# A change to a kernel

A Trainium2 kernel in raw Bass. Each change is traced through the code before it is run; then its result is given, and at the end why.

## The kernel

This version passes the check below. Parts that the changes do not touch are left out, as marked.

~~~python
import numpy as np
import concourse.bass as bass
from concourse import mybir
from concourse.alu_op_type import AluOpType as ALU
from contextlib import ExitStack
F32 = mybir.dt.float32
F32R = mybir.dt.float32r
BF16 = mybir.dt.bfloat16
U32 = mybir.dt.uint32
ACT = mybir.ActivationFunctionType
AX = mybir.AxisListType
P = 128
NB, LEN, DM = 2, 4096, 256
STEPS = LEN // P
TILES = NB * STEPS
TOK = NB * LEN
KD = DM // P
DI, NH, HD, NS = 512, 8, 64, 128
CONV = DI + 2 * NS
CT = CONV // P
TAPS = 4
HALO = TAPS - 1
KI = DI // P
ZA = DI // 2 - NH
EPS = 1e-5
NE, TOPK, CAP = 64, 8, 128
FI, FS = 128, 512
ROW = DM + NE
NEVER = -3.0e38
HALF = P // 2
BOUND, GRID, BURIED = 128.0, 12288.0, 32768.0
def is_number(j):
    return isinstance(j, int)
def plain(v):
    return v.bitcast(F32)
def follows(step):
    return not is_number(step) or step > 0
def build(nc, x_d, w_in_d, conv_w_d, conv_b_d, dt_bias_d, a_log_d, d_d, norm_w_d, w_out_d,
          gate_d, sgate_d, sgu_d, sdown_d, egu_d, edown_d, out_d):
    tokens_d = nc.dram_tensor("token_table", (TOK + CAP, ROW), F32, kind="Internal").ap()
    routed_d = nc.dram_tensor("routed_sum", (TOK + CAP, DM), F32, kind="Internal").ap()
    counts_d = nc.dram_tensor("count_table", ((TILES + 1) * NE, P), F32, kind="Internal").ap()
    shared_d = nc.dram_tensor("shared_rows", (STEPS // 4, P, NB * DM), F32, kind="Internal").ap()
    xnt_d = nc.dram_tensor("normed_transposed", (STEPS, P, KD * NB * P), F32, kind="Internal").ap()
    ctx = ExitStack()
    with ctx:
        def sb(name, shape, dt=F32):
            return ctx.enter_context(nc.sbuf_tensor(name, shape, dt))
        phase = []
        def sem(name):
            if not phase:
                phase.append(ExitStack())
            phase.append(phase[0].enter_context(nc.semaphore(name)))
            return phase[-1]
        def end_phase():
            numbers = sorted(s.num for s in phase[1:])
            starts = [n for n in numbers if n - 1 not in numbers]
            with nc.Block() as block:
                @block.sync
                def _(eng):
                    for n in starts:
                        end = n
                        while end in numbers:
                            end += 1
                        eng.sem_clear(range(n, end))
            phase.pop(0).close()
            phase.clear()
        def sems(name, n=2):
            return [sem(f"{name}{k}") for k in range(n)]
        x_all = sb("x_all", [P, NB, STEPS, DM])
        counts = sb("counts", [P, P])
        ends = sb("ends", [P, STEPS])
        wsgu_hi, wsgu_lo = (sb(f"wsgu_{part}", [P, KD, 2 * FS], F32R) for part in ("hi", "lo"))
        wsdown_hi, wsdown_lo = (sb(f"wsdown_{part}", [P, FS // P, DM], F32R) for part in ("hi", "lo"))
        shared_tanh = sb("shared_tanh", [P, NB, STEPS])
        identity = sb("identity", [P, P])
        upto = sb("upto", [P, P])
        beyond = sb("beyond", [P, P])
        ones = sb("ones", [P, P])
        upto_bf = sb("upto_bf", [P, P], BF16)
        identity_bf = sb("identity_bf", [P, P], BF16)
        later_bf = sb("later_bf", [P, P], BF16)
        count_now = sb("count_now", [P, 1])
        minus_half = sb("minus_half", [P, NB])
        bank = [ctx.enter_context(nc.psum_tensor(f"bank{k}", [P, 512], F32)) for k in range(6)]
        bank_s = ctx.enter_context(nc.psum_tensor("bank_s", [P, 2, 512], F32))
        bank += [bank_s[:, k, :] for k in range(2)]
        memory = ExitStack()
        arena = [memory.enter_context(nc.sbuf_tensor("mamba_arena", [P, 21250], F32)), 0]
        def view(*shape):
            n = int(np.prod(shape))
            v = arena[0][:, arena[1]:arena[1] + n]
            arena[1] += n
            assert arena[1] <= arena[0].shape[1], arena[1]
            names = "abcd"[:len(shape)]
            if len(shape) > 1:
                v = v.rearrange(f"p ({' '.join(names)}) -> p {' '.join(names)}",
                                **{k: s for k, s in zip(names[1:], shape[1:])})
            return v
# ... lines 100 to 112 left out
        gate_z = view(NB, DI)
        decay = view(NB, NH, P)
        cb_b = view(2, NB, P)
        cb, b_tok = cb_b[:, 0], cb_b[:, 1]
        x_tok = view(NB, NH, HD)
        xdt = view(NB, NH, HD)
        xw = view(NB, NH, HD)
        y = view(NB, NH, HD)
        yt = view(NB, KI, P)
        state = view(NB, NH, HD)
        o_norm = view(NB, DM)
        x2_norm = view(NB, DM)
        x2t = view(KD, NB, P)
        weights = view(NB, NE)
        squares = view(DI)
        decays = view(3, NB, NH)
        st_x, st_o, st_2 = view(NB, 6), view(NB, 6), view(NB, 6)
        mv_x, mv_o, mv_2 = view(NB, 2), view(NB, 2), view(NB, 2)
# ... lines 131 to 143 left out
        chosen = memory.enter_context(nc.sbuf_tensor("chosen", [P, NB, NE], BF16))
        def part(name, *shape):
            return memory.enter_context(nc.sbuf_tensor(name, [P, *shape], F32R))
        E_IN = 2 * DI + 2 * NS + NH
        w_in_hi, w_in_lo = part("w_in_hi", KD, E_IN), part("w_in_lo", KD, E_IN)
        xnt_hi, xnt_lo = part("xnt_hi", KD, NB, HALO + P), part("xnt_lo", KD, NB, HALO + P)
        run_moving = part("run_moving", NH, P)
        run_fixed = part("run_fixed", NB, P)
        head_of = memory.enter_context(nc.sbuf_tensor("head_of", [P, NH], F32))
        run_t = memory.enter_context(nc.sbuf_tensor("run_t", [P, P], F32))
        run_parts = memory.enter_context(nc.sbuf_tensor("run_parts", [P, 2, NB, 2, 2 * NH], F32))
        a_all = memory.enter_context(nc.sbuf_tensor("a_all", [P, 6 * NH], F32))
# ... lines 156 to 160 left out
        zeros = memory.enter_context(nc.sbuf_tensor("zeros", [P, ROW], F32))
# ... lines 162 to 169 left out
        with nc.Block() as block:
            @block.gpsimd
            def _(pool):
                for m, v in ((identity, 0.0), (upto, 1.0), (beyond, 1.0), (ones, 1.0), (minus_half, -0.5)):
                    nc.gpsimd.memset(m[:, :], v).then_inc(s_mem, 1)
                pool.wait_ge(s_mem, 5)
                nc.gpsimd.affine_select(out=identity[:, :], in_=identity[:, :], compare_op=ALU.not_equal,
                                        fill=1.0, base=0, pattern=[[-1, P]], channel_multiplier=1).then_inc(s_sel, 1)
                nc.gpsimd.affine_select(out=upto[:, :], in_=upto[:, :], compare_op=ALU.is_ge,
                                        fill=0.0, base=0, pattern=[[1, P]], channel_multiplier=-1).then_inc(s_sel, 1)
                nc.gpsimd.affine_select(out=beyond[:, :], in_=beyond[:, :], compare_op=ALU.is_gt,
                                        fill=0.0, base=0, pattern=[[-1, P]], channel_multiplier=1).then_inc(s_sel, 1)
            @block.vector
            def _(dve):
                nc.vector.memset(zeros[:, :], 0.0)
                for half_of in (xnt_hi, xnt_lo):
                    nc.vector.memset(plain(half_of[:, :, :, 0:HALO]), 0.0)
                nc.vector.memset(state, 0.0)
                nc.vector.memset(count_now[:, :], 0.0)
                dve.wait_ge(s_sel, 3)
                nc.vector.tensor_copy(upto_bf[:, :], upto[:, :])
                nc.vector.tensor_copy(identity_bf[:, :], identity[:, :])
                nc.vector.tensor_scalar(later_bf[:, :], beyond[:, :], -BURIED, None, ALU.mult)
                nc.vector.tensor_reduce(head_of[:, :], identity[:, :].rearrange("p (m h) -> p h m", h=NH), AX.X,
                                        ALU.add).then_inc(s_head, 1)
                nc.vector.memset(plain(run_fixed[:, :, :]), 0.0).then_inc(s_head, 1)
                dve.wait_ge(s_head, 2)
                for b in range(NB):
                    nc.vector.tensor_copy(run_fixed[32 * b:32 * b + 32, b, :], ones[32 * b:32 * b + 32, :])
                nc.vector.tensor_scalar(run_moving[HALF:P, :, :], head_of[HALF:P, :].unsqueeze(2).broadcast_to([HALF, NH, P]),
                                        -1.0, None, ALU.mult)
                dve.wait_ge(s_wraw, 16 * 8)
                nc.vector.tensor_copy(w_gate[:, :, NE], w_sgate)
                for k in range(KI):
                    nc.vector.tensor_scalar(w_out[:, k, :], w_out[:, k, :], norm_w[:, k, :], None, ALU.mult)
                dve.wait_ge(s_high, 1)
                nc.vector.tensor_tensor(w_in_lo[:, :, :], w_in_raw, plain(w_in_hi[:, :, :]), ALU.subtract)
# ... lines 207 to 209 left out
            def _(act):
                act.wait_ge(s_wraw, 16 * 8)
                nc.scalar.activation(a_neg, a_neg, ACT.Exp).then_inc(s_alog, 1)
                act.wait_ge(s_wload, 16 * 4)
                nc.scalar.activation(w_in_hi[:, :, :], w_in_raw, ACT.Copy).then_inc(s_high, 1)
            @block.sync
            def _(sp_):
                sp_.dma_start(w_out, w_out_d.rearrange("(k p) m -> p k m", p=P)).then_inc(s_wraw, 16)
                sp_.dma_start(norm_w, norm_w_d.rearrange("p (k one) -> p k one", one=1)).then_inc(s_wraw, 16)
                sp_.dma_start(conv_w, conv_w_d).then_inc(s_wraw, 16)
                sp_.dma_start(conv_b, conv_b_d.rearrange("p (c one) -> p c one", one=1)).then_inc(s_wraw, 16)
                for b in range(NB):
                    sp_.dma_start(a_neg[:, b, :], a_log_d.partition_broadcast(P)).then_inc(s_wraw, 16)
                    sp_.dma_start(dt_bias[:, b, :], dt_bias_d.partition_broadcast(P)).then_inc(s_wload, 16)
                sp_.dma_start(d_skip, d_d.partition_broadcast(P)).then_inc(s_wraw, 16)
                sp_.dma_start(w_in_raw, w_in_d.rearrange("(k p) e -> p k e", p=P)).then_inc(s_wload, 16)
                sp_.dma_start(w_gate[:, :, 0:NE], gate_d.rearrange("(k p) e -> p k e", p=P)).then_inc(s_wload, 16)
                sp_.dma_start(w_sgate, sgate_d).then_inc(s_wraw, 16)
        def of_step(t, j):
            if is_number(j):
                return t[:, :, j]
            if len(t.shape) == 3:
                return t[:, :, bass.ds(j, 1)].rearrange("p b o -> p (b o)")
            return t[:, :, bass.ds(j, 1), :].rearrange("p b o d -> p b (o d)")
# ... lines 234 to 261 left out
        run_high = sem("run_high")
        run_split = sem("run_split")
        run_turned = sem("run_turned")
        run_kept, run_spread = sem("run_kept"), sem("run_spread")
        projected0, projected1, projected2, projected3, projected4, projected5 = sem("projected0"), sem("projected1"), sem("projected2"), sem("projected3"), sem("projected4"), sem("projected5")
        newest0, newest2 = sem("newest0"), sem("newest2")
        tap0_0 = sem("tap0_0")
        tap1_0, tap1_1, tap0_2, tap1_2 = sem("tap1_0"), sem("tap1_1"), sem("tap0_2"), sem("tap1_2")
        conv_ready0, conv_ready1, conv_ready2 = sem("conv_ready0"), sem("conv_ready1"), sem("conv_ready2")
        xc_ready = sem("xc_ready")
        bc_ready = sem("bc_ready")
        gate_ready1, gate_ready0 = sem("gate_ready1"), sem("gate_ready0")
        cb_done = sem("cb_done")
        cb_ready = sem("cb_ready")
        x_turned0, x_turned1 = sem("x_turned0"), sem("x_turned1")
        x_tok_ready0, x_tok_ready1 = sem("x_tok_ready0"), sem("x_tok_ready1")
        xdt_ready0 = sem("xdt_ready0")
        xw_ready0, xw_ready1 = sem("xw_ready0"), sem("xw_ready1")
        skip_ready0, skip_ready1 = sem("skip_ready0"), sem("skip_ready1")
        seg_done0, seg_done1 = sem("seg_done0"), sem("seg_done1")
        exp_ready0, exp_ready1 = sem("exp_ready0"), sem("exp_ready1")
        mix_ready0, mix_ready1 = sem("mix_ready0"), sem("mix_ready1")
        read_done0, read_done1 = sem("read_done0"), sem("read_done1")
        inter_ready0 = sem("inter_ready0")
        state_decayed0 = sem("state_decayed0")
        state_ready0, state_ready1 = sem("state_ready0"), sem("state_ready1")
        intra_done0, intra_done1 = sem("intra_done0"), sem("intra_done1")
        skip_added0, skip_added1 = sem("skip_added0"), sem("skip_added1")
        y_sum0, y_sum1 = sem("y_sum0"), sem("y_sum1")
        y_ready0, y_ready1 = sem("y_ready0"), sem("y_ready1")
        y_turned0, y_turned1 = sem("y_turned0"), sem("y_turned1")
        yt_ready0, yt_ready1 = sem("yt_ready0"), sem("yt_ready1")
        update_done1 = sem("update_done1")
        squares_ready1 = sem("squares_ready1")
        out_done1 = sem("out_done1")
        eps_ready = sem("eps_ready")
        o_stats = sem("o_stats")
        o_mean = sem("o_mean")
        o_var = sem("o_var")
# ... lines 301 to 333 left out
        def real(j):
            return not is_number(j) or 0 <= j < STEPS
        def shared_piece(gate_up, down, c):
            return gate_up[:, c // 2, (c % 2) * FS:(c % 2 + 1) * FS] if c < 4 else down[:, 2 * (c - 4):2 * (c - 4) + 2, :].rearrange("p k d -> p (k d)")
        def draining(i):
            return is_number(i) and i >= STEPS
        def flat(v):
            return v.rearrange("p h d -> p (h d)")
        def per_head(v):
            return v.unsqueeze(2).broadcast_to([P, NH, HD])
        def pipeline(eng, iteration):
            for i in range(DEPTH_1 + 2):
                iteration(i)
            with eng.Fori(DEPTH_1 + 2, STEPS - AHEAD) as i:
                iteration(i)
            for i in range(STEPS - AHEAD, STEPS + DEPTH_1):
                iteration(i)
        with nc.Block() as block:
            @block.sync
            def _(eng):
                def load(j):
                    eng.dma_start(of_step(x_all, j),
                                  x_d[:, bass.ds(j * P, P), :].rearrange("b p d -> p b d")).then_inc(x_loaded, 16)
# ... lines 357 to 362 left out
                eng.dma_start(routed_d.rearrange("(p a) d -> p a d", p=P),
                              zeros[:, 0:DM].unsqueeze(1).broadcast_to([P, rows, DM])).then_inc(tables_zeroed, 16)
                eng.dma_start(tokens_d[TOK:TOK + CAP, :], zeros[:, :]).then_inc(tables_zeroed, 16)
                def iteration(i):
# ... lines 367 to 397 left out
            def _(eng):
                def transpose(out, in_):
                    return nc.tensor.transpose(out, in_, identity[:, :])
                def terms(x, w):
                    return [(n, k, x[i], w[j]) for n, (k, i, j) in
                            enumerate((k, i, j) for k in range(KD) for i, j in ((0, 0), (0, 1), (1, 0)))]
                xnt, w_in, LAST = (xnt_hi, xnt_lo), (w_in_hi, w_in_lo), 3 * KD - 1
                def iteration(i):
                    j0, j1, j2, j3, j4 = i, i - 1, i - 2, i - 3, i - 4
                    if real(j1):
                        if is_number(j1) and real(j1):
                            eng.wait_ge(cb_ready, j1 + 1)
                        eng.wait_ge(xw_ready0, j1 + 1)
                        if real(j1 - 4):
# ... lines 412 to 429 left out
                        last.then_inc(logits_done, 1)
                    if real(j0):
                        eng.wait_ge(x_normed, j0 + 1)
                        for b in range(NB):
                            for k in range(KD):
                                last = transpose(bank[3][:, (k * NB + b) * P:(k * NB + b + 1) * P], x_norm[:, b, k * P:(k + 1) * P])
                        last.then_inc(xn_turned, 1)
                    if real(j1):
                        eng.wait_ge(mix_ready0, j1 + 1)
                        for h in range(NH):
                            last = nc.tensor.matmul(bank[5][:, h * HD:(h + 1) * HD], decay[:, 0, h, :], xdt[:, 0, h, :], start=True, stop=True)
                        last.then_inc(intra_done0, 1)
                    if real(j1):
                        for q in range(2):
                            nc.tensor.matmul(bank_s[:, q, :], run_fixed[:, 1, :], run_moving[:, 4 * q:4 * q + 4, :].rearrange("p h t -> p (h t)"),
                                             start=True, stop=False)
                            last = nc.tensor.matmul(bank_s[:, q, :], identity_bf[:, :], later_bf[:, :].unsqueeze(1).broadcast_to([P, 4, P]),
                                                    start=False, stop=True)
                        last.then_inc(seg_done1, 1)
                    if real(j0):
                        eng.wait_ge(xnt_ready, j0 + 1)
                        for n, k, x, w in terms(xnt, w_in):
                            last = nc.tensor.matmul(bank[2][:, 0:NB * (HALO + P)], w[:, k, DI + NH + 1 * P:DI + NH + 2 * P], x[:, k].rearrange("p b t -> p (b t)"),
                                                    start=n == 0, stop=n == LAST)
                        last.then_inc(projected1, 1)
                    if real(j0):
                        if real(j0 - 4):
                            eng.wait_ge(logit_ready, j0 - 3)
                        for n, k, x, w in terms(xnt, w_in):
                            last = nc.tensor.matmul(bank[4][:, 0:NB * (HALO + P)], w[:, k, DI + NH + 0 * P:DI + NH + 1 * P], x[:, k].rearrange("p b t -> p (b t)"),
                                                    start=n == 0, stop=n == LAST)
                        last.then_inc(projected0, 1)
# ... lines 462 to 473 left out
                    if real(j0):
                        if real(j0 - 1):
                            eng.wait_ge(mix_ready1, j0)
                        for n, k, x, w in terms(xnt, w_in):
                            last = nc.tensor.matmul(bank[6][:, 0:NB * (HALO + P)], w[:, k, DI + NH + 2 * P:DI + NH + 3 * P], x[:, k].rearrange("p b t -> p (b t)"),
# ... lines 479 to 500 left out
                    if real(j1):
                        if is_number(j1) and real(j1):
                            eng.wait_ge(mix_ready1, j1 + 1)
                        for h in range(NH):
                            last = nc.tensor.matmul(bank[2][:, h * HD:(h + 1) * HD], decay[:, 1, h, :], xdt[:, 1, h, :], start=True, stop=True)
                        last.then_inc(intra_done1, 1)
                    if real(j0):
                        if real(j0 - 1):
                            eng.wait_ge(yt_ready0, j0)
                        eng.wait_ge(a_split, j0 + 1)
                        nc.tensor.matmul(bank[4][:, 0:6 * NH], upto[:, :], a_all[:, :], start=True, stop=True)
                        for q, mask in enumerate((beyond, ones)):
                            last = nc.tensor.matmul(bank[4][:, (q + 3) * NB * NH:(q + 4) * NB * NH], mask[:, :], a_all[:, 4 * NH:6 * NH], start=True, stop=True)
                        last.then_inc(sums_done, 1)
# ... lines 515 to 565 left out
                        for c in range(KI):
                            last = transpose(bank[2][:, c * P:(c + 1) * P], xbc[:, c, 1, :])
                        last.then_inc(x_turned1, 1)
                    if real(j0):
                        eng.wait_ge(bc_ready, j0 + 1)
                        for b in range(NB):
                            nc.tensor.matmul(bank[3][:, b * P:(b + 1) * P], xbc[:, 4, b, :], xbc[:, 5, b, :], start=True, stop=True)
                        for b in range(NB):
                            last = transpose(bank[3][:, (NB + b) * P:(NB + b + 1) * P], xbc[:, 4, b, :])
                        last.then_inc(cb_done, 1)
                    if real(j0):
                        eng.wait_ge(x_tok_ready0, j0 + 1)
                        eng.wait_ge(run_spread, j0 + 1)
                        for q in range(2):
                            nc.tensor.matmul(bank_s[:, q, :], run_fixed[:, 0, :], run_moving[:, 4 * q:4 * q + 4, :].rearrange("p h t -> p (h t)"),
                                             start=True, stop=False)
                            last = nc.tensor.matmul(bank_s[:, q, :], identity_bf[:, :], later_bf[:, :].unsqueeze(1).broadcast_to([P, 4, P]),
                                                    start=False, stop=True)
                        last.then_inc(seg_done0, 1)
                    if real(j0):
                        if real(j0 - 1):
                            eng.wait_ge(state_ready1, j0)
                        nc.tensor.matmul(bank[4][:, :], xbc[:, 5, 0, :], flat(state[:, 0]), start=True, stop=True).then_inc(read_done0, 1)
                    if real(j3):
                        if real(j3 + 3):
                            eng.wait_ge(cb_ready, j3 + 4)
                        for b in range(NB):
                            for k in range(KD):
                                last = transpose(bank[3][:, (k * NB + b) * P:(k * NB + b + 1) * P], x2_norm[:, b, k * P:(k + 1) * P])
                        last.then_inc(x2_turned, 1)
                    if real(j0):
                        if real(j0 - 1):
                            eng.wait_ge(yt_ready1, j0)
                        nc.tensor.matmul(bank[5][:, :], xbc[:, 5, 1, :], flat(state[:, 1]), start=True, stop=True).then_inc(read_done1, 1)
                pipeline(eng, iteration)
            @block.scalar
            def _(eng):
                def copy(out, in_):
                    return nc.scalar.activation(out, in_, ACT.Copy)
                def normalise(out, x, shift, scale):
                    for b in range(NB):
                        last = nc.scalar.activation(out[:, b, :], x[b], ACT.Identity, bias=shift[:, b:b + 1], scale=scale[:, b:b + 1])
                    return last
                def iteration(i):
# ... lines 610 to 612 left out
                    if real(j1):
                        eng.wait_ge(seg_done0, j1 + 1)
                        both = bank_s[:, :, :].rearrange("p q f -> p (q f)")
                        nc.scalar.activation(both, both, ACT.Exp).then_inc(exp_ready0, 1)
                    if real(j4):
# ... lines 618 to 638 left out
                    if real(j1):
                        eng.wait_ge(seg_done1, j1 + 1)
                        both = bank_s[:, :, :].rearrange("p q f -> p (q f)")
                        nc.scalar.activation(both, both, ACT.Exp).then_inc(exp_ready1, 1)
                    if real(j0):
# ... lines 644 to 682 left out
                        eng.wait_ge(y_turned0, j1 + 1)
                        copy(yt[:, 0].rearrange("p c t -> p (c t)"), bank[4][:, :]).then_inc(yt_ready0, 1)
                    if real(j2):
                        if is_number(j2) and real(j2):
                            eng.wait_ge(o_shift, j2 + 1)
                        normalise(o_norm, [bank[0][:, b * DM:(b + 1) * DM] for b in range(NB)], shift_o, rs_o).then_inc(o_applied, 1)
                    if real(j4):
                        eng.wait_ge(max_ready, j4 + 1)
                        for b in range(NB):
                            last = nc.scalar.activation(expd[:, b, :], logit[:, b, 0:NE], ACT.Exp, bias=neg_max[:, b:b + 1])
                        last.then_inc(expd_ready, 1)
                    if real(j0):
                        if is_number(j0) and real(j0 - 1):
                            eng.wait_ge(xw_ready1, j0)
                        eng.wait_ge(sums_done, j0 + 1)
                        nc.scalar.activation(decays.rearrange("p q b h -> p (q b h)"), bank[4][:, 4 * NH:10 * NH], ACT.Exp).then_inc(decays_ready, 1)
                    if not draining(i):
                        nc.scalar.preload_act_table_set("silu_and_others")
                    if real(j0):
                        eng.wait_ge(z_projected1, j0 + 1)
                        nc.scalar.activation(gate_z[:, 0, ZA:DI], bank[0][:, 0:DI - ZA], ACT.Silu).then_inc(gate_ready1, 1)
                    if real(j0):
                        eng.wait_ge(run_turned, j0 + 1)
                        if real(j0 - 1):
                            eng.wait_ge(run_spread, j0)
                        copy(run_t[0:HALF, :], bank[2][0:HALF, 0:P]).then_inc(run_kept, 1)
                        for b in range(NB):
                            rows = slice(HALF + 32 * b, HALF + 32 * b + 32)
                            copy(run_fixed[rows, b, :], bank[2][rows, 0:P])
                    if real(j0):
                        if real(j0 - 1):
# ... lines 714 to 730 left out
                    if real(j0):
                        eng.wait_ge(cb_done, j0 + 1)
                        copy(cb_b.rearrange("p q b t -> p (q b t)"), bank[3][:, :]).then_inc(cb_ready, 1)
                    if real(j1):
                        if is_number(j1) and real(j1):
# ... lines 736 to 749 left out
            def _(eng):
                def tt(out, a, b, op):
                    return nc.vector.tensor_tensor(out, a, b, op)
                def iteration(i):
# ... lines 754 to 766 left out
                    if real(j1):
                        eng.wait_ge(x_tok_ready1, j1 + 1)
                        tt(xdt[:, 1], x_tok[:, 1], per_head(sp["dt"][:, 1, :]), ALU.mult)
                    if real(j5):
                        if is_number(j5) and real(j5):
                            eng.wait_ge(counts_ready, j5 + 1)
                        eng.nop(nofuse=True)
                        nc.vector.tensor_copy(count_now[:, :], counts[:, P - 1:P])
                    if real(j1):
                        eng.wait_ge(read_done0, j1 + 1)
                        tt(y[:, 0], bank[4][:, :].rearrange("p (h d) -> p h d", h=NH), per_head(decays[:, 0, 0, :]), ALU.mult).then_inc(inter_ready0, 1)
                    if real(j0):
                        eng.wait_ge(x_scale, j0 + 1)
                        nc.vector.scalar_tensor_tensor(shift_x, mv_x[:, :, 0], -1.0, rs_x, ALU.mult, ALU.mult).then_inc(x_shift, 1)
                    if real(j1):
                        if real(j1 - 1):
                            eng.wait_ge(squares_ready1, j1)
                        eng.wait_ge(read_done1, j1 + 1)
                        tt(y[:, 1], bank[5][:, :].rearrange("p (h d) -> p h d", h=NH), per_head(decays[:, 0, 1, :]), ALU.mult)
                    if real(j1):
                        eng.wait_ge(exp_ready0, j1 + 1)
                        tt(decay[:, 0], bank_s[:, :, :].rearrange("p q (h t) -> p (q h) t", t=P),
                           cb[:, 0, :].unsqueeze(1).broadcast_to([P, NH, P]), ALU.mult).then_inc(mix_ready0, 1)
                    if real(j2):
                        eng.wait_ge(out_done1, j2 + 1)
                        for b in range(NB):
                            last = nc.vector.bn_stats(st_o[:, b, :], bank[0][:, b * DM:(b + 1) * DM])
                        last.then_inc(o_stats, 1)
                    if real(j3):
                        eng.wait_ge(x2_scale, j3 + 1)
                        nc.vector.scalar_tensor_tensor(shift_2, mv_2[:, :, 0], -1.0, rs_2, ALU.mult, ALU.mult).then_inc(x2_shift, 1)
                    if real(j0):
                        eng.wait_ge(xnt_high_ready, j0 + 1)
                        tt(xnt_lo[:, :, :, HALO:], bank[3][:, :].rearrange("p (k b t) -> p k b t", k=KD, b=NB), plain(xnt_hi[:, :, :, HALO:]), ALU.subtract).then_inc(xnt_ready, 1)
                    if real(j2):
                        eng.wait_ge(o_stats, j2 + 1)
                        eng.nop(nofuse=True)
# ... lines 804 to 813 left out
                        for b in range(NB):
                            last = nc.vector.max(top8[:, b, :], logit[:, b, 0:NE])
                        last.then_inc(top_found, 1)
                    if real(j4):
                        eng.wait_ge(top_found, j4 + 1)
                        eng.nop(nofuse=True)
                        for b in range(NB):
                            last = nc.vector.match_replace(rest[:, b, :], top8[:, b, :], logit[:, b, 0:NE], NEVER)
                        last.then_inc(rest_ready, 1)
                    if real(j1):
                        eng.wait_ge(state_decayed0, j1 + 1)
                        tt(state[:, 0], bank[1][:, :].rearrange("p (h d) -> p h d", h=NH), state[:, 0], ALU.add).then_inc(state_ready0, 1)
                    if real(j1):
                        eng.wait_ge(exp_ready1, j1 + 1)
                        tt(decay[:, 1], bank_s[:, :, :].rearrange("p q (h t) -> p (q h) t", t=P),
                           cb[:, 1, :].unsqueeze(1).broadcast_to([P, NH, P]), ALU.mult).then_inc(mix_ready1, 1)
                    if real(j0):
                        eng.wait_ge(newest0, j0 + 1)
                        nc.vector.scalar_tensor_tensor(half[:, 0], bank[4][:, 0:NB * (HALO + P)].rearrange("p (b t) -> p b t", b=NB)[:, :, 0:0 + P], conv_w[:, 0, 0:1],
                                                       half[:, 0], ALU.mult, ALU.add)
                        nc.vector.scalar_tensor_tensor(half[:, 1], bank[2][:, 0:NB * (HALO + P)].rearrange("p (b t) -> p b t", b=NB)[:, :, 0:0 + P], conv_w[:, 1, 0:1],
                                                       half[:, 1], ALU.mult, ALU.add).then_inc(tap0_0, 1)
                    if real(j2):
                        eng.wait_ge(o_scale, j2 + 1)
                        nc.vector.scalar_tensor_tensor(shift_o, mv_o[:, :, 0], -1.0, rs_o, ALU.mult, ALU.mult).then_inc(o_shift, 1)
                    if real(j4):
                        eng.wait_ge(rest_ready, j4 + 1)
                        tt(chosen[:, :, :], rest, logit[:, :, 0:NE], ALU.not_equal).then_inc(chosen_ready, 1)
                    if real(j0):
                        eng.wait_ge(z_projected0, j0 + 1)
# ... lines 844 to 877 left out
                    if real(j0):
                        eng.wait_ge(a_ready, j0 + 1)
                        nc.vector.tensor_scalar(sp["a_grid"], sp["a"], -BOUND, GRID, ALU.max, ALU.add).then_inc(a_grid, 1)
                    if real(j0):
                        eng.wait_ge(a_grid, j0 + 1)
                        nc.vector.tensor_scalar(steps_a[:, :, 0, :], sp["a_grid"], -GRID, None, ALU.add).then_inc(a_high, 1)
                    if real(j0):
                        eng.wait_ge(a_high, j0 + 1)
                        nc.vector.scalar_tensor_tensor(steps_a[:, :, 1, :], sp["a"], -BOUND, steps_a[:, :, 0, :], ALU.max, ALU.subtract).then_inc(a_split, 1)
                    if real(j0):
                        eng.wait_ge(newest2, j0 + 1)
# ... lines 889 to 896 left out
                    if real(j0):
                        eng.wait_ge(decays_ready, j0 + 1)
                        sums = bank[4][:, 0:4 * NH].rearrange("p (b k) -> p b k", b=NB).unsqueeze(1).broadcast_to([P, 2, NB, 2 * NH])
                        nc.vector.tensor_copy(run_parts[:, :, :, 0, :].bitcast(F32R), sums).then_inc(run_high, 1)
                    if real(j0):
                        eng.wait_ge(run_high, j0 + 1)
                        sums = bank[4][:, 0:4 * NH].rearrange("p (b k) -> p b k", b=NB).unsqueeze(1).broadcast_to([P, 2, NB, 2 * NH])
                        tt(run_parts[:, :, :, 1, :], sums, run_parts[:, :, :, 0, :], ALU.subtract).then_inc(run_split, 1)
                    if real(j0):
# ... lines 906 to 919 left out
                                                       half[:, 5], ALU.mult, ALU.add).then_inc(tap0_2, 1)
                    if real(j0):
                        eng.wait_ge(tap0_2, j0 + 1)
                        nc.vector.scalar_tensor_tensor(half[:, 4], bank[3][:, 0:NB * (HALO + P)].rearrange("p (b t) -> p b t", b=NB)[:, :, 1:1 + P], conv_w[:, 4, 1:2],
                                                       half[:, 4], ALU.mult, ALU.add)
                        nc.vector.scalar_tensor_tensor(half[:, 5], bank[7][:, 0:NB * (HALO + P)].rearrange("p (b t) -> p b t", b=NB)[:, :, 1:1 + P], conv_w[:, 5, 1:2],
                                                       half[:, 5], ALU.mult, ALU.add).then_inc(tap1_2, 1)
                    if real(j0):
                        eng.wait_ge(tap1_2, j0 + 1)
                        nc.vector.scalar_tensor_tensor(half[:, 4], bank[3][:, 0:NB * (HALO + P)].rearrange("p (b t) -> p b t", b=NB)[:, :, 2:2 + P], conv_w[:, 4, 2:3],
                                                       half[:, 4], ALU.mult, ALU.add)
                        nc.vector.scalar_tensor_tensor(half[:, 5], bank[7][:, 0:NB * (HALO + P)].rearrange("p (b t) -> p b t", b=NB)[:, :, 2:2 + P], conv_w[:, 5, 2:3],
                                                       half[:, 5], ALU.mult, ALU.add).then_inc(conv_ready2, 1)
                    if real(j1):
                        eng.wait_ge(update_done1, j1 + 1)
                        tt(state[:, 1], bank[4][:, :].rearrange("p (h d) -> p h d", h=NH), state[:, 1], ALU.add).then_inc(state_ready1, 1)
                    if real(j4):
                        eng.wait_ge(picked_ready, j4 + 1)
                        nc.vector.tensor_reduce(top_sum, picked, AX.X, ALU.add).then_inc(top_sum_ready, 1)
                    if real(j4):
                        eng.wait_ge(top_sum_ready, j4 + 1)
                        nc.vector.reciprocal(top_inv, top_sum).then_inc(top_inverse, 1)
                    if real(j2):
                        eng.wait_ge(x2_ready, j2 + 1)
                        x_now = of_step(x_all, j2)
                        for b in range(NB):
                            last = nc.vector.bn_stats(st_2[:, b, :], x_now[:, b, :])
                        last.then_inc(x2_stats, 1)
                    if real(j2):
# ... lines 949 to 953 left out
                    if real(j0):
                        eng.wait_ge(x_tok_ready0, j0 + 1)
                        tt(xdt[:, 0], x_tok[:, 0], per_head(sp["dt"][:, 0, :]), ALU.mult).then_inc(xdt_ready0, 1)
                    if real(j4):
                        if is_number(j4) and real(j4):
# ... lines 959 to 965 left out
            def _(eng):
                def tt(out, a, b, op):
                    return nc.gpsimd.tensor_tensor(out, a, b, op)
                def iteration(i):
# ... lines 970 to 989 left out
                    if real(j1):
                        tt(x_tok[:, 0], x_tok[:, 0], per_head(d_skip), ALU.mult).then_inc(skip_ready0, 1)
                    if real(j1):
                        eng.wait_ge(inter_ready0, j1 + 1)
                        eng.wait_ge(skip_ready0, j1 + 1)
                        tt(y[:, 0], y[:, 0], x_tok[:, 0], ALU.add).then_inc(skip_added0, 1)
                    if real(j1):
                        tt(state[:, 0], state[:, 0], per_head(decays[:, 2, 0, :]), ALU.mult).then_inc(state_decayed0, 1)
                    if is_number(i) and 0 < i < 7:
                        eng.wait_ge(shared_high, i)
# ... lines 1000 to 1006 left out
                            eng.wait_ge(squares_ready1, j2 + 1)
                        eng.nop(nofuse=True)
                        nc.gpsimd.tensor_scalar(eps_o, square_sum, EPS / DI, EPS * EPS, ALU.mult, ALU.add).then_inc(eps_ready, 1)
                    if real(j2):
                        if is_number(j2) and real(j2):
                            eng.wait_ge(o_mean, j2 + 1)
                        eng.wait_ge(eps_ready, j2 + 1)
                        tt(ve_o, mv_o[:, :, 1], eps_o, ALU.add).then_inc(o_var, 1)
                    if real(j2):
                        eng.wait_ge(o_var, j2 + 1)
                        tt(rs_o, ve_o, minus_half[:, :], ALU.pow).then_inc(o_scale, 1)
                    if real(j1):
                        tt(x_tok[:, 1], x_tok[:, 1], per_head(d_skip), ALU.mult).then_inc(skip_ready1, 1)
                    if real(j1):
                        tt(state[:, 1], state[:, 1], per_head(decays[:, 2, 1, :]), ALU.mult)
                    if real(j1):
                        eng.wait_ge(skip_ready1, j1 + 1)
                        tt(y[:, 1], y[:, 1], x_tok[:, 1], ALU.add).then_inc(skip_added1, 1)
                    if real(j0):
                        eng.wait_ge(projected5, j0 + 1)
                        eng.nop(nofuse=True)
                        nc.gpsimd.tensor_copy(xnt_hi[:, :, :, 0:HALO], xnt_hi[:, :, :, P:P + HALO])
                        nc.gpsimd.tensor_copy(xnt_lo[:, :, :, 0:HALO], xnt_lo[:, :, :, P:P + HALO])
                    if real(j1):
                        tt(xw[:, 1], xdt[:, 1], per_head(decays[:, 1, 1, :]), ALU.mult).then_inc(xw_ready1, 1)
                    if real(j4):
                        if is_number(j4) and real(j4):
                            eng.wait_ge(top_found, j4 + 1)
                        eng.nop(nofuse=True)
                        nc.gpsimd.tensor_scalar(neg_max, top8[:, :, 0], -1.0, None, ALU.mult).then_inc(max_ready, 1)
                    if real(j1):
                        eng.wait_ge(y_sum1, j1 + 1)
                        tt(flat(y[:, 1]), flat(y[:, 1]), gate_z[:, 1, :], ALU.mult).then_inc(y_ready1, 1)
                    if real(j2):
                        eng.wait_ge(o_applied, j2 + 1)
                        x_now = of_step(x_all, j2)
                        tt(x_now, x_now, o_norm, ALU.add).then_inc(x2_ready, 1)
                    if real(j0):
                        if real(j0 - 1):
                            eng.wait_ge(seg_done1, j0)
                        eng.wait_ge(run_kept, j0 + 1)
                        tt(run_moving[0:HALF, :, :], run_t[0:HALF, :].unsqueeze(1).broadcast_to([HALF, NH, P]),
                           head_of[0:HALF, :].unsqueeze(2).broadcast_to([HALF, NH, P]), ALU.mult).then_inc(run_spread, 1)
                    if real(j4):
                        if is_number(j4) and real(j4):
                            eng.wait_ge(chosen_ready, j4 + 1)
                        eng.wait_ge(expd_ready, j4 + 1)
                        tt(picked, expd, chosen[:, :, :], ALU.mult).then_inc(picked_ready, 1)
                    if real(j4):
                        if real(j4 - 1):
                            eng.wait_ge(stored_weights, 32 * j4)
                        eng.wait_ge(top_inverse, j4 + 1)
                        tt(weights, picked, top_inv.unsqueeze(2).broadcast_to([P, NB, NE]), ALU.mult).then_inc(weights_ready, 1)
                    if real(j0):
                        eng.wait_ge(xdt_ready0, j0 + 1)
                        tt(xw[:, 0], xdt[:, 0], per_head(decays[:, 1, 0, :]), ALU.mult).then_inc(xw_ready0, 1)
                pipeline(eng, iteration)
        end_phase()
        memory.close()
        arena[:] = sb("experts_arena", [P, 18700]), 0
        shared = view(NB, STEPS // 2, DM)
        carry_spread, late = shared[:, 1, 0, 0:NE], shared[:, 1, 0, NE:2 * NE]
        ends_before = (shared[:, 0, 0:STEPS * P // (2 * DM), :].rearrange("p a d -> p (a d)").bitcast(BF16)
                       .rearrange("p (i j) -> p i j", j=P))
        carry_from = view(P)
        fold = view(NE // 2).bitcast(BF16)
        chunk_of = view(NE)
        first_of = view(NE)
        slot = view(1)
        limit = view(NE)
        limit_now = view(2 * 2)
# ... lines 1078 to 1101 left out
        arena[1] = max(arena[1], pairs_end)
        shared_now = sb("shared_now", [P, NB * DM])
        xt_hi, xt_lo = ([sb(f"xt_{part}{v}", [P, KD, NB * P], F32R) for v in range(2)] for part in ("hi", "lo"))
        silu_s, act_s = (sb(f"{part}_s", [P, 2, FS // P, NB * P]) for part in ("silu", "act"))
        act_hi, act_lo = ([sb(f"act_{part}{v}", [P, FS // P, NB * P], F32R) for v in range(2)] for part in ("hi", "lo"))
        row_of = sb("row_of", [P, NE], U32)
        row_now = sb("row_now", [P, 2 * 2], U32)
        gather_now = sb("gather_now", [P, 2, 2], U32)
        scatter_now = sb("scatter_now", [P, 2, 2], U32)
        carry_matrix, carry_moved, carry_ready = sem("carry_matrix"), sem("carry_moved"), sem("carry_ready")
        late_from, late_only, late_carry, limit_ready = sem("late_from"), sem("late_only"), sem("late_carry"), sem("limit_ready")
# ... lines 1113 to 1168 left out
        LEAD = 3
        def real(j, steps):
            return not is_number(j) or 0 <= j < steps
        def halves(eng, iteration):
            for d in range(2):
                for odd in range(2):
                    iteration(2 * d + odd, odd, d)
            with eng.Fori(2, 8) as d:
                for odd in range(2):
                    iteration(2 * d + odd, odd, d)
            for odd in range(2):
                iteration(16 + odd, odd, 8)
        def tile_of(t, b, j):
            return t[:, b, j, :] if is_number(j) else t[:, b, bass.ds(j, 1), :].rearrange("p o d -> p (o d)")
        def tokens_of(d, g):
            return d.rearrange("(b l) d -> b l d", b=NB)[:, bass.ds(g * P, P), :].rearrange("b p d -> p b d")
        with nc.Block() as block:
# ... lines 1186 to 1238 left out
                def load_tile(t):
                    eng.dma_start(xt[:, t % 2].rearrange("p k t -> p (k t)"), xnt_d[24 + t, :, :]).then_inc((xt_loaded, m_xt_loaded)[t % 2], 16)
                def load_sums(k, step, loaded):
                    eng.dma_start(routed[:, k], tokens_of(routed_d[0:TOK, :], step)).then_inc(loaded, 16)
                def store(step, stored):
                    eng.dma_start(tokens_of(out_rows, step), x_all[:, :, step, :]).then_inc(stored, 16)
                def load_later(n):
                    eng.dma_start(later_shared.rearrange("p b d -> p (b d)"), shared_d[n, :, :]).then_inc(later_loaded, 16)
# ... lines 1247 to 1286 left out
            def _(eng):
                def transpose(out, in_):
                    return nc.tensor.transpose(out, in_, identity[:, :])
                def up_shared(out, c, v):
                    for f in range(2):
                        columns = slice(f * FS + c * P, f * FS + (c + 1) * P)
                        parts = [(w, x, k) for k in range(KD) for w, x in ((wsgu_hi, xt_hi[v]), (wsgu_hi, xt_lo[v]), (wsgu_lo, xt_hi[v]))]
                        for n, (w, x, k) in enumerate(parts):
                            last = nc.tensor.matmul(out[:, f * 256:(f + 1) * 256], w[:, k, columns], x[:, k, :],
                                                    start=n == 0, stop=n == len(parts) - 1)
                    return last
                def down_shared(out, b, v):
                    for c in range(FS // P):
                        for n, (x, w) in enumerate(((act_hi[v], wsdown_hi), (act_hi[v], wsdown_lo), (act_lo[v], wsdown_hi))):
                            last = nc.tensor.matmul(out[:, b * DM:(b + 1) * DM], x[:, c, b * P:(b + 1) * P], w[:, c, :],
                                                    start=c + n == 0, stop=c == FS // P - 1 and n == 2)
                    return last
# ... lines 1304 to 1401 left out
                OUT = (0, 5, 6, 7)
# ... lines 1403 to 1429 left out
                def copy(out, in_):
                    return nc.scalar.activation(out, in_, ACT.Copy)
# ... lines 1432 to 1532 left out
                def split_tile(t):
                    eng.wait_ge((xt_loaded, m_xt_loaded)[t % 2], (272, 144)[t % 2] + 16 * (t // 2))
                    copy(xt_hi[t % 2][:, :, :], xt[:, t % 2]).then_inc(m_xt_high, 1)
# ... lines 1536 to 1584 left out
            def _(eng):
# ... lines 1586 to 1595 left out
                for half in range(2):
                    chunks = slice(half * STEPS // 2, (half + 1) * STEPS // 2)
                    nc.vector.tensor_tensor(ends_before[:, chunks, :], ends[:, chunks].unsqueeze(2).broadcast_to([P, STEPS // 2, P]),
                                            past_end.unsqueeze(1).broadcast_to([P, STEPS // 2, P]), ALU.is_lt
                                            ).then_inc(ends_compared, 1)
                eng.wait_ge(chunks_counted, 1)
# ... lines 1602 to 1726 left out
                OUT = (0, 5, 6, 7)
                def gate_of(n):
                    nc.vector.tensor_scalar(gate_s[:, n % 2, :], of_step(shared_tanh, 24 + n), 1.0, 0.5, ALU.add, ALU.mult).then_inc(m_gate_ready, 1)
                def split_tile(t):
                    eng.wait_ge(m_xt_high, t + 9)
                    nc.vector.tensor_tensor(xt_lo[t % 2][:, :, :], xt[:, t % 2], plain(xt_hi[t % 2][:, :, :]), ALU.subtract).then_inc(m_xt_split, 1)
# ... lines 1733 to 1832 left out
            def _(eng):
# ... lines 1834 to 1903 left out
                def stored_sums(n):
                    eng.wait_ge(routed_loaded1, 16 * n + 16)
                    if n > 1:
                        eng.wait_ge(f_ready1, n - 1)
                    nc.gpsimd.tensor_tensor(f_sum[:, n % 2, 1], routed[:, 1], shared[:, :, 2 * n, :], ALU.add).then_inc(f_added1, 1)
                    eng.wait_ge(routed_loaded3, 16 * n + 16)
                    if n > 1:
                        eng.wait_ge(f_ready3, n - 1)
                    nc.gpsimd.tensor_tensor(f_sum[:, n % 2, 3], routed[:, 3], shared[:, :, 2 * n + 1, :], ALU.add).then_inc(f_added3, 1)
                stored_sums(0)
                stored_sums(1)
                for n in range(8):
# ... lines 1916 to 1924 left out
                    eng.wait_ge(f_var123, n + 1)
                    nc.gpsimd.tensor_tensor(frs[:, v, 1:4], fve[:, v, 1:4], minus_half[:, :].unsqueeze(1).broadcast_to([P, 3, NB]), ALU.pow).then_inc(f_scale123, 1)
                    eng.wait_ge(f_normed1, n + 1)
                    x_now = of_step(x_all, 2 * n)
# ... lines 1929 to 1941 left out
def kernel(**inputs):
# ... lines 1943 to 1945 left out
    def by_partition(v):
        return np.moveaxis(v.reshape(-1, P, *v.shape[1:]), 1, 0)
# ... lines 1948 to 1956 left out
    laid = {f"in_{k}": np.ascontiguousarray(v) for k, v in laid.items()}
    nc = bacc.Bacc("TRN2", target_bir_lowering=False, num_devices=1)
    args = [nc.dram_tensor(k, v.shape, mybir.dt.from_np(v.dtype), kind="ExternalInput").ap() for k, v in laid.items()]
    out = nc.dram_tensor("out_0", (NB, LEN, DM), F32, kind="ExternalOutput").ap()
# ... lines 1961 to 1964 left out
~~~

## The check

Each version is built for the chip and then run in the instruction-level simulator with its race detector on. The run must end, and the outputs must be finite and agree with the reference within bounds. A version can fail by a data race, a semaphore race, a deadlock, NaN or inf, wrong values, a read of memory that it has not written, or a refusal by the build. The simulator fills memory that was never written with NaN and refuses most reads of bytes that still belong to an earlier tile.

## Change 1, to the kernel above

~~~diff
--- before.py
+++ after.py
@@ -28,7 +28,7 @@
 ROW = DM + NE
 NEVER = -3.0e38
 HALF = P // 2
-BOUND, GRID, BURIED = 128.0, 12288.0, 32768.0
+BOUND, GRID, DECAY_TOP = 128.0, 12288.0, 2.0
 def is_number(j):
     return isinstance(j, int)
 def plain(v):
@@ -79,7 +79,6 @@
         ones = sb("ones", [P, P])
         upto_bf = sb("upto_bf", [P, P], BF16)
         identity_bf = sb("identity_bf", [P, P], BF16)
-        later_bf = sb("later_bf", [P, P], BF16)
         count_now = sb("count_now", [P, 1])
         minus_half = sb("minus_half", [P, NB])
         bank = [ctx.enter_context(nc.psum_tensor(f"bank{k}", [P, 512], F32)) for k in range(6)]
@@ -189,7 +188,6 @@
                 dve.wait_ge(s_sel, 3)
                 nc.vector.tensor_copy(upto_bf[:, :], upto[:, :])
                 nc.vector.tensor_copy(identity_bf[:, :], identity[:, :])
-                nc.vector.tensor_scalar(later_bf[:, :], beyond[:, :], -BURIED, None, ALU.mult)
                 nc.vector.tensor_reduce(head_of[:, :], identity[:, :].rearrange("p (m h) -> p h m", h=NH), AX.X,
                                         ALU.add).then_inc(s_head, 1)
                 nc.vector.memset(plain(run_fixed[:, :, :]), 0.0).then_inc(s_head, 1)
@@ -273,6 +271,7 @@
         gate_ready1, gate_ready0 = sem("gate_ready1"), sem("gate_ready0")
         cb_done = sem("cb_done")
         cb_ready = sem("cb_ready")
+        cb_masked = sem("cb_masked")
         x_turned0, x_turned1 = sem("x_turned0"), sem("x_turned1")
         x_tok_ready0, x_tok_ready1 = sem("x_tok_ready0"), sem("x_tok_ready1")
         xdt_ready0 = sem("xdt_ready0")
@@ -441,10 +440,8 @@
                         last.then_inc(intra_done0, 1)
                     if real(j1):
                         for q in range(2):
-                            nc.tensor.matmul(bank_s[:, q, :], run_fixed[:, 1, :], run_moving[:, 4 * q:4 * q + 4, :].rearrange("p h t -> p (h t)"),
-                                             start=True, stop=False)
-                            last = nc.tensor.matmul(bank_s[:, q, :], identity_bf[:, :], later_bf[:, :].unsqueeze(1).broadcast_to([P, 4, P]),
-                                                    start=False, stop=True)
+                            last = nc.tensor.matmul(bank_s[:, q, :], run_fixed[:, 1, :], run_moving[:, 4 * q:4 * q + 4, :].rearrange("p h t -> p (h t)"),
+                                                    start=True, stop=True)
                         last.then_inc(seg_done1, 1)
                     if real(j0):
                         eng.wait_ge(xnt_ready, j0 + 1)
@@ -577,10 +574,8 @@
                         eng.wait_ge(x_tok_ready0, j0 + 1)
                         eng.wait_ge(run_spread, j0 + 1)
                         for q in range(2):
-                            nc.tensor.matmul(bank_s[:, q, :], run_fixed[:, 0, :], run_moving[:, 4 * q:4 * q + 4, :].rearrange("p h t -> p (h t)"),
-                                             start=True, stop=False)
-                            last = nc.tensor.matmul(bank_s[:, q, :], identity_bf[:, :], later_bf[:, :].unsqueeze(1).broadcast_to([P, 4, P]),
-                                                    start=False, stop=True)
+                            last = nc.tensor.matmul(bank_s[:, q, :], run_fixed[:, 0, :], run_moving[:, 4 * q:4 * q + 4, :].rearrange("p h t -> p (h t)"),
+                                                    start=True, stop=True)
                         last.then_inc(seg_done0, 1)
                     if real(j0):
                         if real(j0 - 1):
@@ -785,8 +780,9 @@
                         tt(y[:, 1], bank[5][:, :].rearrange("p (h d) -> p h d", h=NH), per_head(decays[:, 0, 1, :]), ALU.mult)
                     if real(j1):
                         eng.wait_ge(exp_ready0, j1 + 1)
-                        tt(decay[:, 0], bank_s[:, :, :].rearrange("p q (h t) -> p (q h) t", t=P),
-                           cb[:, 0, :].unsqueeze(1).broadcast_to([P, NH, P]), ALU.mult).then_inc(mix_ready0, 1)
+                        eng.wait_ge(cb_masked, j1 + 1)
+                        nc.vector.scalar_tensor_tensor(decay[:, 0], bank_s[:, :, :].rearrange("p q (h t) -> p (q h) t", t=P), DECAY_TOP,
+                                                       cb[:, 0, :].unsqueeze(1).broadcast_to([P, NH, P]), ALU.min, ALU.mult).then_inc(mix_ready0, 1)
                     if real(j2):
                         eng.wait_ge(out_done1, j2 + 1)
                         for b in range(NB):
@@ -825,8 +821,8 @@
                         tt(state[:, 0], bank[1][:, :].rearrange("p (h d) -> p h d", h=NH), state[:, 0], ALU.add).then_inc(state_ready0, 1)
                     if real(j1):
                         eng.wait_ge(exp_ready1, j1 + 1)
-                        tt(decay[:, 1], bank_s[:, :, :].rearrange("p q (h t) -> p (q h) t", t=P),
-                           cb[:, 1, :].unsqueeze(1).broadcast_to([P, NH, P]), ALU.mult).then_inc(mix_ready1, 1)
+                        nc.vector.scalar_tensor_tensor(decay[:, 1], bank_s[:, :, :].rearrange("p q (h t) -> p (q h) t", t=P), DECAY_TOP,
+                                                       cb[:, 1, :].unsqueeze(1).broadcast_to([P, NH, P]), ALU.min, ALU.mult).then_inc(mix_ready1, 1)
                     if real(j0):
                         eng.wait_ge(newest0, j0 + 1)
                         nc.vector.scalar_tensor_tensor(half[:, 0], bank[4][:, 0:NB * (HALO + P)].rearrange("p (b t) -> p b t", b=NB)[:, :, 0:0 + P], conv_w[:, 0, 0:1],
@@ -1060,6 +1056,9 @@
                     if real(j0):
                         eng.wait_ge(xdt_ready0, j0 + 1)
                         tt(xw[:, 0], xdt[:, 0], per_head(decays[:, 1, 0, :]), ALU.mult).then_inc(xw_ready0, 1)
+                    if real(j0):
+                        eng.wait_ge(cb_ready, j0 + 1)
+                        tt(cb, cb, upto[:, :].unsqueeze(1).broadcast_to([P, NB, P]), ALU.mult).then_inc(cb_masked, 1)
                 pipeline(eng, iteration)
         end_phase()
         memory.close()
~~~

### Trace

1. Hunks in order.
   - Constants: `BURIED` goes, `DECAY_TOP = 2.0` comes.
   - `later_bf` [P, P] BF16 goes, both its allocation and its setup write on Vector.
   - Semaphore `cb_masked` is added to the first pipeline phase.
   - Tensor, seg1 (j1) and seg0 (j0): the second, bf16 matmul into `bank_s[:, q, :]` goes. The first becomes `start=True, stop=True` and carries the increments of `seg_done1` and `seg_done0`.
   - Vector, mix0: adds `wait_ge(cb_masked, j1 + 1)`. The multiply becomes `scalar_tensor_tensor` with min 2.0, then mult by `cb[:, 0]`.
   - Vector, mix1: the same form with `cb[:, 1]` and no new wait.
   - GpSimd, end of the iteration: waits `cb_ready`, multiplies `cb` by `upto` in place, increments `cb_masked`.

2. Are there leftovers of removed names? The printed uses of `later_bf` are its allocation, its setup write and two matmuls, and all are gone. `BURIED` was used only by that write. `beyond` is still read by the sums matmul, so its `affine_select` and the count `s_sel` of 3 stay meaningful. No semaphore was incremented by the removed Vector write, so `s_head` still reaches 2.

3. Is each seg group still well formed? For q=0 and q=1 the output is one 512-column bank, with 4 heads of 128 columns. One fp32 output per bank is one full bank. `start=True` clears and overwrites it, so no stale value is added. `last` is the q=1 matmul. The Trainium skill's TensorE page says matmuls complete in program order, so an increment on q=1 covers q=0.

4. Does the mask have the right orientation? The cb matmul has `xbc[:, 4, b, :]` stationary and `xbc[:, 5, b, :]` moving, so row is source s and column is target t. `upto` keeps 1 where t - s >= 0 and fills 0.0 elsewhere. `beyond` is 1 where s - t > 0. The old burial struck s > t, exactly the zeros of `upto`. The diagonal is kept in both versions.

5. Does the clamp alter kept entries? For t >= s the exponent is the difference of running sums of nonpositive terms, so it is at most 0 plus rounding, and exp is about 1 or less. Then min(·, 2.0) leaves it alone. For s=5, t=9: exp(run9 - run5) * cb, as before. For s=9, t=5: min(exp(positive), 2) * 0 = 0 in magnitude. The intra matmul therefore gets the same values as before.

6. Can the struck entries overflow? The bound is 128 per token, so an exponent may reach 127 * 128 = 16256, and fp32 exp passes its range near 88.7. The old burial of 32768 kept this exponent negative; now ACT may write +inf into `bank_s`. The next reader takes min(inf, 2) = 2, and 2 * 0 = 0. A NaN would need inf * 0 or inf - inf. The min comes before the product, and the matmul sums finite fp32 inputs. The values before exp are finite. So no infinity leaves `bank_s` through mix0 or mix1. Whether an intermediate infinity in PSUM is itself reported depends on the simulator's finite checks and on the input sizes, neither of which is printed. This stays open as a risk.

7. Are the new Vector operands legal? `decay[:, 0]` is [P, 8, 128] in SBUF, in0 is the PSUM view [P, 8, 128], and in1 is `cb` broadcast [P, 8, 128] in SBUF. Only one tensor input is in PSUM, which is the limit the skill's PSUM page gives. There is only one SBUF tensor input, so the different-quadrant hang has no form here. The argument order (out, in0, scalar, in1, op0, op1) matches the tap instructions. On GpSimd, `cb` and `upto` both live in SBUF, and the broadcast is [P, 2, 128] to match `cb`.

8. Who writes `cb` before the GpSimd read? ACT does: `copy(cb_b..., bank[3][:, :]).then_inc(cb_ready, 1)`. At i=0 GpSimd waits `cb_ready` >= 1. At i=10 it waits 11. At i=31, the last real j0, it waits 32. The write is complete at that count. `upto` was finished in the earlier block, before `s_sel` reached 3. Multiplying in place is elementwise, and each Q7 core touches only its own partitions.

9. Do Vector's reads follow the mask? At i=1, j1=0, mix0 waits `cb_masked` >= 1. Mix1 comes later in the same iteration, on the same sequencer, so that wait has already passed, and the single increment covers both halves of `cb`. At i=32, j1=31, the wait is 32 and 32 increments exist. Iterations beyond have no real j1.

10. Does the GpSimd write of tile i overtake Vector's reads of tile i-1? PE waits `mix_ready1` >= j0 before the bank[6] projection, then issues the cb matmuls. ACT waits `cb_done` j0+1, and GpSimd waits `cb_ready` j0+1. Mix1 of tile i-1 increments `mix_ready1` to i. That chain puts both reads before ACT's copy and before the mask. The next ACT copy is likewise after the mask, through `cb_masked`, mix0, mix1, `mix_ready1`. In the other direction, `b_tok` is not touched by the mask: `cb` is `cb_b[:, 0]` only.

11. Can the new GpSimd wait deadlock? It is the last item of iteration i. `cb_ready` i+1 needs PE's cb matmuls of iteration i and ACT's copy. The printed waits on GpSimd's results on the way name results placed earlier in GpSimd's iteration i or before. Work such as `x_tok` and `state` scaling for the tile belongs to iteration i+1, and PE itself already waits `cb_ready` j3+4 = i+1 in iteration i before the x2 transposes. The `cb_masked` count that Vector's mix0 of iteration i+1 waits for comes from iteration i of GpSimd. No cycle closes. Parts of the ACT and GpSimd iterations are left out and are not guessed at.

12. Are the `bank_s` handovers intact with fewer matmuls? Seg1 is issued after PE's wait `mix_ready0` j1+1, so mix0 has read the bank. The bank[6] projection follows `mix_ready1` j0, and exp waits `seg_done`. The GpSimd rewrite of `run_moving[0:HALF]` waits `seg_done1` j0, which now fires on the last reader in the group, the q=1 matmul. Those orders hold.

13. Semaphore and space: one more handle in a phase whose names start runs of `sem_clear` by number. `end_phase` gathers it because `sem` appends it, and the clear comes in a following block. `cb_masked` has one incrementing engine and one waiting engine, so no other increment can meet the wait. SBUF shrinks by 256 bytes per partition.

14. Weighing. Order, shapes, mask and counts all close on printed lines. The riskiest new access is the in-place GpSimd write of `cb`, closed by `eng.wait_ge(cb_ready, j0 + 1)` in front and `eng.wait_ge(cb_masked, j1 + 1)` behind. The one live doubt is exp reaching inf in the struck triangle, which min turns to 2 before the product; if the check objects to infinities on the way, it would fail there first. The forecast is a narrow pass, with that as the alternative.

Verdict before the run: it passes the check (chance of passing: 57 in 100).

### Result

The version produced NaN or inf.

~~~text
NonfiniteError: dt.float32@bank_s_set:[[1024, 128], [1, 1024]]_acted has 65017 nonfinite elements, 49.604034423828125%
~~~

## Trying a fix

Step 6 found this: 65017 nonfinite elements lie within the 8 * 128 * 127 / 2 = 65024 struck entries of `bank_s`, whose exponents are positive without `later_bf`. The min at 2.0 follows `ACT.Exp`. Both exp sites need the exponent capped at 0 beforehand, without the burying matmul.

~~~diff
--- before.py
+++ after.py
@@ -273,4 +273,5 @@
         cb_ready = sem("cb_ready")
         cb_masked = sem("cb_masked")
+        seg_capped0, seg_capped1 = sem("seg_capped0"), sem("seg_capped1")
         x_turned0, x_turned1 = sem("x_turned0"), sem("x_turned1")
         x_tok_ready0, x_tok_ready1 = sem("x_tok_ready0"), sem("x_tok_ready1")
@@ -609,5 +610,7 @@
                         eng.wait_ge(seg_done0, j1 + 1)
                         both = bank_s[:, :, :].rearrange("p q f -> p (q f)")
-                        nc.scalar.activation(both, both, ACT.Exp).then_inc(exp_ready0, 1)
+                        nc.scalar.activation(both, both, ACT.Relu, scale=-1.0).then_inc(seg_capped0, 1)
+                        eng.wait_ge(seg_capped0, j1 + 1)
+                        nc.scalar.activation(both, both, ACT.Exp, scale=-1.0).then_inc(exp_ready0, 1)
                     if real(j4):
                         if real(j4 - 1):
@@ -635,5 +638,7 @@
                         eng.wait_ge(seg_done1, j1 + 1)
                         both = bank_s[:, :, :].rearrange("p q f -> p (q f)")
-                        nc.scalar.activation(both, both, ACT.Exp).then_inc(exp_ready1, 1)
+                        nc.scalar.activation(both, both, ACT.Relu, scale=-1.0).then_inc(seg_capped1, 1)
+                        eng.wait_ge(seg_capped1, j1 + 1)
+                        nc.scalar.activation(both, both, ACT.Exp, scale=-1.0).then_inc(exp_ready1, 1)
                     if real(j0):
                         eng.wait_ge(projected1, j0 + 1)
~~~

`Relu` with scale -1 gives max(-x, 0), and `Exp` with scale -1 gives exp(min(x, 0)), so `bank_s` stays within 0 to 1 and nonpositive exponents keep their value. The two added waits are on increments that ACT itself issued just before, so they add no cross-engine cycle. New risks are two more semaphores and the activation table choice beside the preload; the mask of `cb`, not yet proven by a run, could hide a second fault. Chance of passing: 83 in 100.

The patched version passed the check.

The run confirms that capping the exponent before `Exp`, with the masked `cb` multiplied in afterwards, satisfies the check; the patched version was not run on a chip. The patch cures the fault and keeps the bf16 matmul out. It adds one ACT pass and one self-wait per half, and makes the min with `DECAY_TOP` redundant. "`bank_s` stays within 0 to 1" holds only after `Exp`: `Relu` may leave up to 16256 there. The hunks were not tested singly.

## Why change 1 failed

The rule comes from the message and the stated check: an infinity left in `bank_s` counts as a failure, even if the next instruction would remove it. Before the change, the `start=False` matmul added -32768 to each struck exponent, so one of at most 16256 became -16512 or less and exp gave 0.

On a chip the later arithmetic makes min(inf, 2) * 0 = 0, so the outputs would likely be unharmed (not run).

The trace in hindsight. Step 6 found the mechanism but did not follow it to a verdict: "Whether an intermediate infinity in PSUM is itself reported depends on the simulator's finite checks and on the input sizes, neither of which is printed." The printed check does not spell out intermediates, but it lists "NaN or inf" as a failure of its own, beside the demand that the outputs be finite.

The input sizes are indeed not printed. Yet the code points at large decays: `BOUND` clips a single token at 128, already above 88.7, and `BURIED` of 32768 exceeds the 16256 that the bound permits. Even one unit per token passes 88.7 over 127 tokens.

Step 14 then called this the one live doubt and still forecast a narrow pass, which was wrong. Step 5 holds for the kept entries. For the struck entry s=9, t=5 it looked only at the product after the min, not at what exp itself writes. The run of the patched version showed no second fault, and the mask of `cb` by `upto` passed with it.

To carry over. When a mask is moved from before an exp to after it, compute the largest exponent of the struck entries at the exp itself. This check counted the infinities that the exp wrote, so a clamp or zero factor in the next instruction comes too late for it.
